# A change to a kernel

A Trainium2 kernel in raw Bass. Each change is traced through the code before it is run; then its result is given, and at the end why.

## The inputs

The reference program's inputs, by name, type and shape:

~~~text
L0_attn_x: float32 [4, 2048, 512]
L0_attn_norm_w: float32 [512]
L0_attn_in_proj_w: float32 [2320, 512]
L0_attn_conv_w: float32 [1280, 4]
L0_attn_conv_b: float32 [1280]
L0_attn_dt_bias: float32 [16]
L0_attn_A_log: float32 [16]
L0_attn_D: float32 [16]
L0_attn_gnorm_w: float32 [1024]
L0_attn_out_proj_w: float32 [512, 1024]
L0_ffn_w_router: float32 [512, 64]
L0_ffn_b_router: float32 [64]
L0_ffn_we_gate: float32 [64, 512, 256]
L0_ffn_we_up: float32 [64, 512, 256]
L0_ffn_we_down: float32 [64, 256, 512]
L0_ffn_ws_gate: float32 [512, 256]
L0_ffn_ws_up: float32 [512, 256]
L0_ffn_ws_down: float32 [256, 512]
L0_c: float32 [4, 512]
L0_wmod: float32 [512, 3072]
~~~

## The kernel

This version passes the check below. Parts that the changes do not touch are left out, as marked.

~~~python
import concourse.bass as bass
from concourse import mybir
from contextlib import ExitStack
FP32 = mybir.dt.float32
FP32R = mybir.dt.float32r
BF16 = mybir.dt.bfloat16
I32 = mybir.dt.int32
U32 = mybir.dt.uint32
ALU = mybir.AluOpType
ACT = mybir.ActivationFunctionType
AX = mybir.AxisListType
P = 128
BATCH, SEQ, DM = 4, 2048, 512
# ... lines 14 to 16 left out
KD = DM // P
DI = 1024
KI = DI // P
NH, HD = 16, 64
NE = 10
TAPS = 4
DIN = 2 * DI + 2 * P + NH
EXPERTS, TOPK, FF = 64, 8, 256
# ... lines 25 to 35 left out
ROW = DM + EXPERTS
KEY = 1 << 20
# ... lines 38 to 41 left out
NACC = 2
def wait_apart(eng, sem, value, passed):
    eng.wait_ge(sem, value)
    eng.sem_inc(passed, 1)
def at_least(eng, sem, value):
    if isinstance(value, int) and value <= 0:
        return
    eng.wait_ge(sem, value)
class Order:
    def __init__(self, eng, sem, per):
        self.eng, self.sem, self.per = eng, sem, per
    def begin(self, chunk):
        self.base, self.n = chunk * self.per, 0
    def mark(self, ins):
        ins.then_inc(self.sem, 1)
        self.n += 1
        return self.n
    def wait(self, n=None):
        self.eng.wait_ge(self.sem, self.base + (self.n if n is None else n))
    def wait_apart(self, passed):
        wait_apart(self.eng, self.sem, self.base + self.n, passed)
    def end(self):
        assert self.n == self.per, (self.n, self.per)
def program(nc, x, c_t, w_mod, w_in, conv_w, conv_b, dt_bias, a_log, d_skip, norm_w, gnorm_w,
# ... lines 66 to 73 left out
    with ExitStack() as top:
        sems = {}
        def sem(name):
            sems[name] = nc.alloc_semaphore(name=name)
            return sems[name]
        def tile(stack, name, shape, dt=FP32):
            return stack.enter_context(nc.sbuf_tensor(name, shape, dt))
        bank = [top.enter_context(nc.psum_tensor(f"bank{i}", [P, 1024], FP32)) for i in range(4)]
        def half(i):
            return bank[i // 2][:, (i % 2) * 512:(i % 2) * 512 + 512]
        ident = tile(top, "ident", [P, P])
        tri = tile(top, "tri", [P, P])
# ... lines 86 to 89 left out
        nbase = tile(top, "nbase", [P, EXPERTS])
        mixer(nc, top, sem, tile, bank, half, locals())
        passed = sems.pop("passed")
# ... lines 93 to 96 left out
        sems["passed"] = passed
        route_tables = tables(nc, top, sem, tile, bank, half, locals())
        ff = feed_forward(nc, top, tile)
        experts(nc, top, sem, tile, bank, half, locals(), route_tables, ff)
        combine(nc, top, sem, tile, bank, half, locals(), ff)
def mixer(nc, top, sem, tile, bank, half, env):
# ... lines 103 to 109 left out
    ident, tri, tri_strict, ones, iota_e, iota_p, nbase = (env[k] for k in (
        "ident", "tri", "tri_strict", "ones", "iota_e", "iota_p", "nbase"))
    with ExitStack() as ph:
        def sb(name, shape, dt=FP32):
            return tile(ph, name, shape, dt)
        mod = sb("mod", [P, 2, 5, DM])
        w_in = sb("w_in", [P, KD, DIN])
        w_out = sb("w_out", [P, KI, DM])
        conv_w = sb("conv_w", [P, NE, TAPS])
        conv_b = sb("conv_b", [P, NE])
        dt_bias = sb("dt_bias", [P, NH])
        a_neg = sb("a_neg", [P, NH])
        d_skip = sb("d_skip", [P, NH])
        norm_w = sb("norm_w", [P, KD])
        gnorm_w = sb("gnorm_w", [P, KI])
        w_router = sb("w_router", [P, KD, EXPERTS])
# ... lines 126 to 132 stand in the diff
        tri_bf = sb("tri_bf", [P, P], BF16)
        ones_bf = sb("ones_bf", [P, P], BF16)
        s_zero = sem("s_zero")
# ... lines 136 to 138 left out
        s_const = sem("s_const")
# ... lines 140 to 144 left out
        with ExitStack() as st:
# ... lines 146 to 161 left out
            with nc.Block() as block:
                @block.sync
                def _(sp):
# ... lines 165 to 172 left out
                    sp.dma_start(list_dram.rearrange("(p m j) a -> p m (j a)", p=P, m=LREP),
                                 pad_id[:].unsqueeze(1).to_broadcast([P, LREP, P])).then_inc(s_list, 16)
# ... lines 175 to 183 left out
                def _(pool):
                    nc.gpsimd.memset(ident[:], 0.0).then_inc(s_const, 1)
                    nc.gpsimd.memset(tri[:], 1.0).then_inc(s_const, 1)
                    nc.gpsimd.memset(tri_strict[:], 1.0).then_inc(s_const, 1)
                    nc.gpsimd.memset(ones[:], 1.0).then_inc(s_const, 1)
                    nc.gpsimd.memset(starts[:], 1.0).then_inc(s_const, 1)
                    nc.gpsimd.memset(ends[:], 1.0).then_inc(s_const, 1)
# ... lines 191 to 197 stand in the diff
                                            base=0, pattern=[[-1, P]], channel_multiplier=1).then_inc(s_const, 1)
                    nc.gpsimd.affine_select(out=tri[:], in_=tri[:], compare_op=ALU.is_ge, fill=0.0,
                                            base=0, pattern=[[1, P]], channel_multiplier=-1).then_inc(s_const, 1)
                    nc.gpsimd.affine_select(out=tri_strict[:], in_=tri_strict[:], compare_op=ALU.is_gt, fill=0.0,
                                            base=0, pattern=[[1, P]], channel_multiplier=-1).then_inc(s_const, 1)
                    nc.gpsimd.memset(starts[:].rearrange("p (b c) -> p b c", b=BATCH)[:, :, 0:1], 0.0).then_inc(s_const, 1)
                    nc.gpsimd.memset(ends[:].rearrange("p (b c) -> p b c", b=BATCH)[:, :, CPB - 1:CPB], 0.0).then_inc(s_const, 1)
# ... lines 205 to 218 left out
                    pool.wait_ge(s_const, 16)
                    nc.gpsimd.tensor_copy(tri_bf[:], tri_strict[:]).then_inc(s_const, 1)
                @block.scalar
                def _(act):
                    act.wait_ge(s_const, 8)
                    act.dma_start(h2_dram[TOKENS:TOKENS + P, :], zeros[:]).then_inc(s_zero, 16)
                    for dram in acc_dram:
                        act.dma_start(dram.rearrange("(p n) d -> p n d", p=P),
                                      zeros[:, 0:DM].unsqueeze(1).to_broadcast([P, TOKENS // P + 1, DM])).then_inc(s_zero, 16)
# ... lines 228 to 233 left out
                    for k in range(KD):
                        nc.scalar.activation(w_in[:, k, 0:DIN // 2], w_in[:, k, 0:DIN // 2], ACT.Copy,
                                             scale=norm_w[:, k:k + 1]).then_inc(s_act_set, 1)
                    for k in range(KI):
                        nc.scalar.activation(w_out[:, k, :], w_out[:, k, :], ACT.Copy,
                                             scale=gnorm_w[:, k:k + 1]).then_inc(s_act_set, 1)
# ... lines 240 to 250 left out
                def _(dve):
# ... lines 252 to 285 left out
                            dve.wait_ge(s_mod, n + 5)
                            nc.vector.tensor_tensor(row, mod_abs[:], mod_sign[:], ALU.mult).then_inc(s_mod, 1)
                            n += 6
# ... lines 289 to 294 stand in the diff
        st1 = sb("st1", [P, 6])
        mv1 = sb("mv1", [P, 2])
        ve1 = sb("ve1", [P, 1])
# ... lines 298 to 301 left out
        junk = sb("junk", [P, DI], mybir.dt.bfloat16)
        ssq = sb("ssq", [P, 1])
        rre = sb("rre", [P, 1])
# ... lines 305 to 314 stand in the diff
        sp_r = sb("sp_r", [P, NH])
        sp_s = sb("sp_s", [P, NH])
        sp_q = sb("sp_q", [P, NH])
        sp_p = sb("sp_p", [P, NH])
        sp_m = sb("sp_m", [P, NH])
        dt = sb("dt", [P, NH])
# ... lines 321 to 327 stand in the diff
        x1s = sb("x1s", [P, DI])
        x2s = sb("x2s", [P, DI])
        lm = sb("lm", [P, NH * P])
        tmp_s = sb("tmp_s", [P, DI])
        y = sb("y", [P, DI])
# ... lines 333 to 335 left out
        y_t = sb("y_t", [P, KI, P])
# ... lines 337 to 358 left out
        picked = sb("picked", [P, EXPERTS], BF16)
# ... lines 360 to 362 left out
        key = sb("key", [P, EXPERTS])
        kmax = sb("kmax", [P, 8])
        w_raw = sb("w_raw", [P, PARTS, WP])
        w_hi = sb("w_hi_m", [P, PARTS, WP], FP32R)
        pos = sb("pos", [P, 2, TOPK], I32)
        x_in = [sem("x_in0"), sem("x_in1")]
        x1_st = [sem("x1_st0"), sem("x1_st1")]
        h2_st = [sem("h2_st0"), sem("h2_st1")]
        list_st = [sem("list_st0"), sem("list_st1")]
        w_ld = [sem(f"w_ld{i}") for i in range(PARTS)]
# ... lines 373 to 379 stand in the diff
                 "hn2_done h2_half h2_done h2T_ps h2T_sb rt_ps rt_th sc_done picked_done rank_ps rank_done pos_done "
                 "dve_sp ln1_var ln1_rs ln2_var ln2_rs rr_var r2_var dve_e dve_f dve_b dve_t1 dve_t2 dve_l wd_done w_hi w_lo").split()
        S = {n: sem(n) for n in names}
# ... lines 383 to 387 left out
        def col(t, chunk):
            if isinstance(chunk, int):
                return t[:, chunk:chunk + 1]
            return t[:, bass.ds(chunk, 1)]
        def rows_of(dram, chunk):
# ... lines 393 to 398 stand in the diff
            return t.unsqueeze(2).to_broadcast([P, t.shape[1], w])
        def steps(eng, step, between={}):
            def one(s):
# ... lines 402 to 411 left out
        def split_hi(act, j, i):
            act.wait_ge(w_ld[i], 16 * (j + 1))
            nc.scalar.copy(w_hi[:, i, :], w_raw[:, i, :]).then_inc(S["w_hi"], 1)
        def split_lo(dve, j, i):
            dve.wait_ge(S["w_hi"], PARTS * j + i + 1)
            nc.vector.tensor_tensor(w_raw[:, i, :].bitcast(FP32R), w_raw[:, i, :],
                                    w_hi[:, i, :].bitcast(FP32), ALU.subtract).then_inc(S["w_lo"], 1)
# ... lines 419 to 426 left out
        with nc.Block() as block:
# ... lines 428 to 466 left out
            def _(pool):
# ... lines 468 to 529 left out
                for p in range(2):
                    pool.wait_ge(list_st[p], 16 * TOPK * NCH // 2)
            @block.scalar
            def _(act):
                def step(e, f, c, t, q, p, ws):
                    if ws is not None:
                        split_hi(act, ws, 0)
                    if c is not None:
                        act.wait_ge(S["dt_done"], c + 1)
# ... lines 539 to 544 left out
                        at_least(act, S["x1s_done"], c)
                        at_least(act, S["yadd_done"], c)
                        nc.scalar.copy(xt[:], bank[1][:]).then_inc(S["xt_sb"], 1)
                        act.wait_ge(S["small_sb"], c + 1)
                        at_least(act, S["yoff_sb"], c)
                        at_least(act, S["x2s_done"], c)
                        nc.scalar.activation(eacs[:], acs[:], ACT.Exp).then_inc(S["exps"], 1)
                        at_least(act, S["states_ps"], c)
# ... lines 553 to 599 stand in the diff
                        nc.scalar.activation(trt[:], half(4)[:, RT:RT + EXPERTS], ACT.Tanh, scale=0.5).then_inc(S["rt_th"], 1)
                    if e is not None:
# ... lines 602 to 604 left out
                    if f is not None:
                        act.wait_ge(S["dt_abs"], f + 1)
                        nc.scalar.activation(sp_u[:], sp_a[:], ACT.Exp, scale=-1.0).then_inc(S["dt_u"], 1)
# ... lines 608 to 635 stand in the diff
                def step(e, f, c, t, q, p, ws):
                    if c is not None:
                        pe.wait_ge(S["xbc_done"], c + 1)
                        at_least(pe, S["rank_done"], c - 1)
                        at_least(pe, S["yadd_done"], c)
                        for i in range(KI):
                            last = nc.tensor.transpose(bank[1][:, i * P:(i + 1) * P], xbc[:, p, i, :], ident[:])
                        last.then_inc(S["xtok_ps"], 1)
                        at_least(pe, S["yT_sb"], c)
                        pe.wait_ge(S["dt_done"], c + 1)
# ... lines 646 to 648 left out
                        nc.tensor.matmul(half(4)[:, 2 * P + NH:2 * P + 2 * NH], ones[:], dta[:], start=True, stop=True).then_inc(S["small_ps"], 1)
                        at_least(pe, S["x1_done"], c)
                        for j in range(2):
# ... lines 652 to 655 left out
                            for i in range(2):
                                at = j * DI + i * 512
                                last = nc.tensor.matmul(dst[:, i * 512:(i + 1) * 512], above[:], lm[:, at:at + 512], start=True, stop=True)
                            last.then_inc(S["rows_ps"], 1)
                    if f is not None:
                        pe.wait_ge(S["xr_done"], f + 1)
                        at_least(pe, S["gz_done"], 2 * f - 1)
                        for k in range(KD):
                            last = nc.tensor.transpose(half(0)[:, k * P:(k + 1) * P], xr[:, k * P:(k + 1) * P], ident[:])
# ... lines 665 to 681 stand in the diff
                        pe.wait_ge(S["h2_done"], t + 1)
                        pe.wait_ge(S["yT_sb"], t + 1)
                        for k in range(KD):
# ... lines 685 to 696 stand in the diff
                        pe.wait_ge(S["h2T_sb"], t + 1)
                        for k in range(KD):
                            last = nc.tensor.matmul(half(4)[:, RT:RT + EXPERTS], h2_t[:, k, :], w_router[:, k, :],
# ... lines 700 to 705 stand in the diff
                        for j in range(2):
# ... lines 707 to 725 stand in the diff
                        pe.wait_ge(S["y_done"], c + 1)
                        pe.wait_ge(S["state_done"], c + 1)
# ... lines 728 to 751 stand in the diff
                tt, ts, stt = nc.vector.tensor_tensor, nc.vector.tensor_scalar, nc.vector.scalar_tensor_tensor
                SERIES, SERIES_IN_ROUTE = 11, 9
                def softplus_series(f, n):
                    if f is None:
                        return
                    if n == 0:
                        dve.wait_ge(S["dt_u"], f + 1)
                        done = ts(sp_r[:], sp_u[:], 2.0, None, ALU.add)
                    else:
                        softplus.wait()
# ... lines 762 to 765 left out
                    elif n == 3:
                        done = tt(sp_q[:], sp_s[:], sp_s[:], ALU.mult)
                    elif n == 4:
                        done = ts(sp_p[:], sp_q[:], 1.0 / 15, 1.0 / 13, ALU.mult, ALU.add)
                    elif n == 5:
                        done = tt(sp_p[:], sp_p[:], sp_q[:], ALU.mult)
                    elif n > 5:
                        done = stt(out=sp_p[:], in0=sp_p[:], scalar=1.0 / (11, 9, 7, 5, 3)[n - 6], in1=sp_q[:],
# ... lines 774 to 779 stand in the diff
                        split_lo(dve, ws, 0)
# ... lines 781 to 787 stand in the diff
                        tt(acs[:, 2 * NH:3 * NH], acs[:, NH:2 * NH], acs[:, 0:NH], ALU.subtract).then_inc(S["small_sb"], 1)
                    if c is not None:
                        dve.wait_ge(S["xt_sb"], c + 1)
                        dve.wait_ge(S["dt_done"], c + 1)
                        at_least(dve, S["x2s_done"], c)
                        tt(heads(x1s[:]), heads(xt[:]), per_head(dt[:]), ALU.mult).then_inc(S["x1s_done"], 1)
# ... lines 794 to 808 stand in the diff
                        early.mark(nc.vector.bn_stats(st1[:], xin[:, p, :]))
                        at_least(dve, S["ln1_stat"], e)
                        early.wait_apart(passed)
                        early.mark(nc.vector.bn_aggr(mv1[:], st1[:]))
                        early.wait()
                        ts(ve1[:], mv1[:, 1:2], LN_EPS, None, ALU.add).then_inc(S["ln1_var"], 1)
                        early.end()
# ... lines 816 to 839 stand in the diff
                    if c is not None:
                        dve.wait_ge(S["yoff_ps"], c + 1)
                        at_least(dve, S["yT_ps"], c)
                        at_least(dve, S["ssq2_done"], c)
                        tt(heads(y[:]), heads(bank[3][:]), per_head(eacs[:, 0:NH]), ALU.mult).then_inc(S["yoff_sb"], 1)
                        dve.wait_ge(S["states_ps"], c + 1)
                        dve.wait_ge(S["tmps_done"], c + 1)
                        tt(state[:], tmp_s[:], bank[2][:], ALU.add).then_inc(S["state_done"], 1)
                    if c is not None:
                        dve.wait_ge(S["ydiag_ps"], c + 1)
                        dve.wait_ge(S["yoff_sb"], c + 1)
                        back.mark(tt(y[:], y[:], bank[1][:], ALU.add))
                        back.wait()
                        dve.wait_ge(S["xd_done"], c + 1)
# ... lines 854 to 860 stand in the diff
                        ts(sc[:], trt[:], 0.5, 0.5, ALU.mult, ALU.add).then_inc(S["sc_done"], 1)
                        dve.wait_ge(S["sc_done"], t + 1)
                        route.mark(tt(swb[:], sc[:], b_router[:], ALU.add))
                        series(0)
                        route.wait_apart(passed)
# ... lines 866 to 868 left out
                        route.wait()
                        route.mark(tt(gs[:], g8[:, :, 0], g8[:, :, 1], ALU.add))
                        series(1)
                        route.wait_apart(passed)
                        route.mark(nc.vector.max(out=gmax[:], in_=gs[:]))
                        series(2)
                        route.wait_apart(passed)
                        route.mark(nc.vector.max_index(out=gidx[:], in_max=gmax[:], in_values=gs[:]))
                        series(3)
                        route.wait()
                        route.mark(nc.vector.tensor_copy(gidf[:], gidx[:]))
                        series(4)
                        route.wait()
                        route.mark(tt(gcmp[:], iota_e[:, 0:GROUPS].unsqueeze(2).to_broadcast([P, GROUPS, TOPG]),
                                      gidf[:, 0:TOPG].unsqueeze(1).to_broadcast([P, GROUPS, TOPG]), ALU.is_equal))
                        route.wait()
                        route.mark(nc.vector.tensor_reduce(gmask[:], gcmp[:], AX.X, ALU.max))
                        series(5)
                        route.wait()
                        route.mark(tt(heads(ms[:], GROUPS, 8), heads(swb[:], GROUPS, 8), per_head(gmask[:], 8), ALU.mult))
                        route.wait_apart(passed)
# ... lines 890 to 898 left out
                        route.wait()
                        route.mark(nc.vector.tensor_reduce(wsum[:], wd[:], AX.X, ALU.add))
                        route.end()
                    if f is not None:
                        dve.wait_ge(S["conv_th"], f + 1)
                        stt(out=xbc[:, 1 - p, :, :].rearrange("p n t -> p (n t)"), in0=xbc[:, 1 - p, :, :].rearrange("p n t -> p (n t)"),
                            scalar=1.0, in1=acc[:].rearrange("p n t -> p (n t)"), op0=ALU.add, op1=ALU.mult).then_inc(S["xbc_done"], 1)
# ... lines 906 to 908 left out
                    if t is not None:
                        place.begin(t)
                        route.wait(13)
                        place.mark(ts(winv[:], wsum[:], 1e-20, None, ALU.add))
                        place.wait()
                        place.mark(nc.vector.reciprocal(winv[:], winv[:]))
                        place.wait()
                        at_least(dve, h2_st[1 - p], 16 * (t // 2))
                        ts(h2[:, 1 - p, DM:ROW], wd[:], winv[:], 0.5 * ROUTED_SCALE, ALU.mult, ALU.mult).then_inc(S["wd_done"], 1)
                    if f is not None:
                        softplus.wait()
                        softplus.end()
                        stt(out=sp_m[:], in0=sp_p[:], scalar=1.0, in1=sp_s[:], op0=ALU.add, op1=ALU.mult)
                        ts(sp_r[:], sp_x[:], 0.0, None, ALU.max).then_inc(S["dve_sp"], 1)
                        dve.wait_ge(S["dve_sp"], 2 * f + 1)
                        stt(out=dt[:], in0=sp_m[:], scalar=2.0, in1=sp_r[:], op0=ALU.mult, op1=ALU.add).then_inc(S["dve_sp"], 1)
                        dve.wait_ge(S["dve_sp"], 2 * f + 2)
                        at_least(dve, S["rows_ps"], 2 * f)
# ... lines 927 to 947 stand in the diff
                        dve.wait_ge(S["out_ps"], c + 1)
                        dve.wait_ge(S["xg_done"], c + 1)
# ... lines 950 to 952 left out
                        back.mark(stt(out=x1[:, p, :], in0=half(7), scalar=r2[:], in1=modrow(G_A, c), op0=ALU.mult, op1=ALU.mult))
                        back.wait()
                        tt(x1[:, p, :], x1[:, p, :], xg[:, p, :], ALU.add).then_inc(S["x1_done"], 1)
# ... lines 956 to 958 left out
                        back.wait_apart(passed)
                        back.mark(nc.vector.bn_aggr(mv2[:], st2[:]))
# ... lines 961 to 966 stand in the diff
    E = EXPERTS
    HB = NBLK // 2
# ... lines 969 to 971 left out
    with ExitStack() as st:
        def sb(name, shape, dt=FP32):
            return tile(st, name, shape, dt)
# ... lines 975 to 1001 left out
        with nc.Block() as block:
# ... lines 1003 to 1015 left out
            def _(dve):
                own = Order(dve, s_own, 0)
                own.begin(0)
                tt, ts = nc.vector.tensor_tensor, nc.vector.tensor_scalar
# ... lines 1020 to 1080 left out
        last = nc.tensor.matmul(acc, a, b, start=(i == 0), stop=(i == len(terms) - 1))
    return last
def feed_forward(nc, top, tile):
    def sb(name, shape, dt=FP32):
        return tile(top, name, shape, dt)
# ... lines 1086 to 1089 left out
WSLOTS = 3
def experts(nc, top, sem, tile, bank, half, env, tab, ff):
    ident, h2_dram, acc_dram = env["ident"], env["h2_dram"], env["acc_dram"]
    hi_dram, lo_dram = env["hi_dram"], env["lo_dram"]
    SLOTS, YSLOTS = 8, 4
    passed = env["sems"]["passed"]
# ... lines 1096 to 1099 left out
    with ExitStack() as st:
        def sb(name, shape, dt=FP32):
            return tile(st, name, shape, dt)
# ... lines 1103 to 1106 left out
        w_in = [sem(f"w_in{i}") for i in range(WSLOTS)]
# ... lines 1108 to 1110 left out
        S = {n: sem("e_" + n) for n in names}
# ... lines 1112 to 1128 left out
        with nc.Block() as block:
# ... lines 1130 to 1220 left out
            def _(act):
                def step(b, q):
# ... lines 1223 to 1238 left out
                    if valid(prev):
# ... lines 1240 to 1243 left out
                        nc.scalar.activation(y[:, r % YSLOTS, :], half(6 + r % 2), ACT.Copy,
                                             scale=xg_flat[:, bass.ds(e + (r * ROW + DM), 1)]).then_inc(S["y_sb"], 1)
# ... lines 1246 to 1274 left out
def combine(nc, top, sem, tile, bank, half, env, ff):
# ... lines 1276 to 1279 left out
    SLOTS = 4
    with ExitStack() as st:
        def sb(name, shape, dt=FP32):
            return tile(st, name, shape, dt)
# ... lines 1284 to 1286 left out
        acc = [sb(f"acc_c{i}", [P, SLOTS, DM]) for i in range(NACC)]
# ... lines 1288 to 1294 left out
        S = {n: sem("c_" + n) for n in names}
# ... lines 1296 to 1477 left out
~~~

## The check

Each version is built for the chip and then run in the instruction-level simulator with its race detector on. The run must end, and the outputs must be finite and agree with the reference within bounds. A version can fail by a data race, a semaphore race, a deadlock, NaN or inf, wrong values, a read of memory that it has not written, or a refusal by the build. The simulator fills memory that was never written with NaN and refuses most reads of bytes that still belong to an earlier tile.

## Change 1, to the kernel above

~~~diff
--- before.py
+++ after.py
@@ -126,7 +126,7 @@
         b_router = sb("b_router", [P, EXPERTS])
         starts = sb("starts", [P, NCH])
         ends = sb("ends", [P, NCH])
-        raw = sb("raw", [P, 2, NE, TAPS - 1 + P])
+        xn_t = sb("xn_t", [P, KD, TAPS - 1 + P])
         state = sb("state", [P, DI])
         tok_id = sb("tok_id", [P, 2], I32)
         zeros = sb("zeros", [P, ROW])
@@ -191,7 +191,7 @@
                     nc.gpsimd.memset(state[:], 0.0).then_inc(s_const, 1)
                     nc.gpsimd.memset(zeros[:], 0.0).then_inc(s_const, 1)
                     nc.gpsimd.memset(ones_bf[:], 1.0).then_inc(s_const, 1)
-                    nc.gpsimd.memset(raw[:], 0.0).then_inc(s_const, 1)
+                    nc.gpsimd.memset(xn_t[:], 0.0).then_inc(s_const, 1)
                     nc.gpsimd.memset(minus_half[:], -0.5).then_inc(s_const, 1)
                     pool.wait_ge(s_const, 11)
                     nc.gpsimd.affine_select(out=ident[:], in_=ident[:], compare_op=ALU.not_equal, fill=1.0,
@@ -289,6 +289,8 @@
                     dve.wait_ge(s_mod, n)
                     nc.vector.tensor_copy(mod_abs[:, 0:1], mod_row[:, 0, 0:1]).then_inc(s_setup, 1)
         RT = 3 * P
+        XGROUPS = 4
+        OLD = TAPS - 1
         passed = sem("passed")
         SH_A, SC_A, G_A, SH_B, SC_B = range(5)
         xin = sb("xin", [P, 2, DM])
@@ -305,10 +307,9 @@
         rr = sb("rr", [P, 1])
         xr = sb("xr", [P, DM])
         xg = sb("xg", [P, 2, DM])
-        xn_t = sb("xn_t", [P, KD, P])
         acc = sb("acc", [P, NE, P])
         xbc = sb("xbc", [P, 2, NE, P])
-        gz = sb("gz", [P, DI])
+        gz = sb("gz", [P, 2, DI])
         sp_x = sb("sp_x", [P, NH])
         sp_a = sb("sp_a", [P, NH])
         sp_u = sb("sp_u", [P, NH])
@@ -321,7 +322,6 @@
         dta = sb("dta", [P, NH])
         xt = sb("xt", [P, DI])
         btok = sb("btok", [P, P])
-        gm = sb("gm", [P, P])
         acs = sb("acs", [P, 3 * NH])
         eacs = sb("eacs", [P, 3 * NH])
         etk = sb("etk", [P, NH])
@@ -373,7 +373,7 @@
         w_st = [sem(f"w_st{i}") for i in range(PARTS)]
         s_mod2 = sem("s_mod2")
         names = ("ln1_stat hn_done h_half h_done ssq_done rr_done xr_done xg_half xg_done "
-                 "xnT_ps xnT_sb xbc_ps raw_sb carry tap0 conv_done conv_th xbc_done dt_raw dt_abs dt_u dt_done "
+                 "xnT_ps xnT_sb xbc_ps carry tap0 taps conv_th xbc_done dt_raw dt_abs dt_u dt_done "
                  "z_ps z_th gz_done xtok_ps xt_sb small_ps small_sb exps btok_sb etk_done rows_ps l_in "
                  "l_exp m_done x1s_done x2s_done tmps_done xd_done yoff_ps yoff_sb states_ps state_done "
                  "ydiag_ps yadd_done y_done ssq2_done r2_done yT_ps yT_sb out_ps x1_done ln2_stat "
@@ -393,6 +393,10 @@
             if isinstance(chunk, int):
                 return dram[chunk * P:(chunk + 1) * P, :]
             return dram[bass.ds(chunk * P, P), :]
+        def group(g):
+            return range(3 * g, min(3 * g + 3, NE))
+        def raw_of(i):
+            return half((1, 0, 6, 7)[i // 3])[:, i % 3 * (OLD + P):(i % 3 + 1) * (OLD + P)]
         def heads(t, n=NH, w=HD):
             return t.rearrange("p (h w) -> p h w", h=n)
         def per_head(t, w=HD):
@@ -553,47 +557,37 @@
                         nc.scalar.activation(btok[:], half(4)[:, P:2 * P], ACT.Copy, scale=col(ends, c)).then_inc(S["btok_sb"], 1)
                     if f is not None:
                         act.wait_ge(S["xnT_ps"], f + 1)
-                        at_least(act, S["z_ps"], 2 * f)
-                        nc.scalar.copy(xn_t[:].rearrange("p k t -> p (k t)"), half(0)).then_inc(S["xnT_sb"], 1)
+                        act.wait_ge(S["carry"], f + 1)
+                        nc.scalar.copy(xn_t[:, :, OLD:], half(0).rearrange("p (k t) -> p k t", k=KD)).then_inc(S["xnT_sb"], 1)
+                    if c is not None:
+                        for j in range(2):
+                            act.wait_ge(S["rows_ps"], 2 * c + j + 1)
+                            nc.scalar.activation(lm[:, j * DI:(j + 1) * DI], (bank[3] if j == 0 else bank[1])[:], ACT.Exp).then_inc(S["l_exp"], 1)
                     if t is not None:
                         act.wait_ge(S["ln2_stat"], t + 1)
                         at_least(act, S["h2_done"], t)
                         nc.scalar.activation(hn2[:], x1[:, 1 - p, :], ACT.Identity, bias=nm2[:], scale=rs2[:]).then_inc(S["hn2_done"], 1)
-                    if c is not None:
-                        for j in range(2):
-                            act.wait_ge(S["rows_ps"], 2 * c + j + 1)
-                            nc.scalar.activation(lm[:, j * DI:(j + 1) * DI], (bank[3] if j == 0 else bank[1])[:], ACT.Exp).then_inc(S["l_exp"], 1)
-                    def projections(g):
-                        act.wait_ge(S["xbc_ps"], 3 * f + g + 1)
-                        n = (4, 4, 2)[g]
-                        nc.scalar.copy(raw[:, 1 - p, 4 * g:4 * g + n, TAPS - 1:],
-                                       half(1 - g % 2)[:, 0:n * P].rearrange("p (n t) -> p n t", n=n)).then_inc(S["raw_sb"], 1)
                     def first_tap(g):
-                        act.wait_ge(S["raw_sb"], 3 * f + g + 1)
+                        act.wait_ge(S["xbc_ps"], XGROUPS * f + g + 1)
                         at_least(act, S["xbc_done"], f)
-                        for i in range(4 * g, min(4 * g + 4, NE)):
-                            last = nc.scalar.activation(acc[:, i, :], raw[:, 1 - p, i, 0:P], ACT.Identity,
+                        for i in group(g):
+                            last = nc.scalar.activation(acc[:, i, :], raw_of(i)[:, 0:P], ACT.Identity,
                                                         bias=conv_b[:, i:i + 1], scale=conv_w[:, i, 0:1])
                         last.then_inc(S["tap0"], 1)
                     if f is not None:
-                        act.wait_ge(S["carry"], f + 1)
-                        projections(0)
                         first_tap(0)
-                    if f is not None:
-                        projections(1)
                         first_tap(1)
                     if e is not None:
                         act.wait_ge(S["ln1_stat"], e + 1)
                         at_least(act, S["h_done"], e)
                         nc.scalar.activation(hn[:], xin[:, p, :], ACT.Identity, bias=nm1[:], scale=rs1[:]).then_inc(S["hn_done"], 1)
                     if f is not None:
-                        projections(2)
+                        first_tap(2)
+                        first_tap(3)
                     if t is not None:
                         act.wait_ge(S["h2T_ps"], t + 1)
                         at_least(act, S["rt_ps"], t)
                         nc.scalar.copy(h2_t[:].rearrange("p k t -> p (k t)"), half(5)).then_inc(S["h2T_sb"], 1)
-                    if f is not None:
-                        first_tap(2)
                     if t is not None:
                         act.wait_ge(S["rt_ps"], t + 1)
                         at_least(act, S["sc_done"], t)
@@ -608,28 +602,28 @@
                     if ws is not None:
                         split_hi(act, ws, 1)
                     if f is not None:
-                        act.wait_ge(S["conv_done"], f + 1)
+                        act.wait_ge(S["taps"], XGROUPS * (f + 1))
                         at_least(act, S["yoff_ps"], f - 1)
                         nc.scalar.activation(xbc[:, 1 - p, :, :], acc[:], ACT.Tanh).then_inc(S["conv_th"], 1)
                     if e is not None:
                         act.wait_ge(S["rr_done"], e + 1)
                         at_least(act, S["xnT_ps"], e)
                         nc.scalar.activation(xr[:], h[:], ACT.Copy, scale=rr[:]).then_inc(S["xr_done"], 1)
+                    if f is not None:
+                        act.wait_ge(S["z_ps"], 2 * f + 1)
+                        at_least(act, S["y_done"], f - 1)
+                        nc.scalar.activation(gz[:, 1 - p, 0:512], half(0), ACT.Tanh, scale=0.5).then_inc(S["z_th"], 1)
+                    if f is not None:
+                        act.wait_ge(S["z_ps"], 2 * f + 2)
+                        nc.scalar.activation(gz[:, 1 - p, 512:1024], half(1), ACT.Tanh, scale=0.5).then_inc(S["z_th"], 1)
+                    if c is not None:
+                        act.wait_ge(S["yT_ps"], c + 1)
+                        at_least(act, S["out_ps"], c)
+                        nc.scalar.copy(y_t[:].rearrange("p k t -> p (k t)"), bank[2][:]).then_inc(S["yT_sb"], 1)
                     if c is not None:
                         act.wait_ge(S["y_done"], c + 1)
                         at_least(act, S["r2_done"], c)
                         nc.scalar.activation(junk[:], y[:], ACT.Square, accum_out=ssq2[:]).then_inc(S["ssq2_done"], 1)
-                    if f is not None:
-                        act.wait_ge(S["z_ps"], 2 * f + 1)
-                        at_least(act, S["y_done"], f)
-                        nc.scalar.activation(gz[:, 0:512], half(0), ACT.Tanh, scale=0.5).then_inc(S["z_th"], 1)
-                    if f is not None:
-                        act.wait_ge(S["z_ps"], 2 * f + 2)
-                        nc.scalar.activation(gz[:, 512:1024], half(1), ACT.Tanh, scale=0.5).then_inc(S["z_th"], 1)
-                    if c is not None:
-                        act.wait_ge(S["yT_ps"], c + 1)
-                        at_least(act, S["out_ps"], c)
-                        nc.scalar.copy(y_t[:].rearrange("p k t -> p (k t)"), bank[2][:]).then_inc(S["yT_sb"], 1)
                 steps(act, step)
             @block.tensor
             def _(pe):
@@ -665,17 +659,17 @@
                         last.then_inc(S["xnT_ps"], 1)
                         pe.wait_ge(S["xnT_sb"], f + 1)
                         at_least(pe, S["gz_done"], 2 * f)
-                        for g in range(3):
-                            if g == 2:
-                                pe.wait_ge(S["raw_sb"], 3 * f + 1)
-                            for i in range((4, 4, 2)[g]):
-                                m = DI + (4 * g + i) * P
+                        for g in range(XGROUPS):
+                            if g == 2 and c is not None:
+                                pe.wait_ge(S["l_exp"], 2 * c + 1)
+                            for i in group(g):
+                                m = DI + i * P
                                 for k in range(KD):
-                                    last = nc.tensor.matmul(half(1 - g % 2)[:, i * P:(i + 1) * P], w_in[:, k, m:m + P],
+                                    last = nc.tensor.matmul(raw_of(i), w_in[:, k, m:m + P],
                                                             xn_t[:, k, :], start=(k == 0), stop=(k == KD - 1))
-                            if g == 2:
+                            if g == XGROUPS - 1:
                                 for k in range(KD):
-                                    last = nc.tensor.matmul(half(1)[:, 2 * P:2 * P + NH], xn_t[:, k, :],
+                                    last = nc.tensor.matmul(half(7)[:, 2 * P:2 * P + NH], xn_t[:, k, OLD:],
                                                             w_in[:, k, DIN - NH:DIN], start=(k == 0), stop=(k == KD - 1))
                             last.then_inc(S["xbc_ps"], 1)
                     if t is not None:
@@ -685,12 +679,6 @@
                             last = nc.tensor.transpose(half(5)[:, k * P:(k + 1) * P], h2[:, 1 - p, k * P:(k + 1) * P], ident[:])
                         last.then_inc(S["h2T_ps"], 1)
                     if c is not None:
-                        pe.wait_ge(S["l_exp"], 2 * c + 1)
-                        at_least(pe, S["state_done"], c)
-                        for j in range(2):
-                            last = nc.tensor.matmul(bank[3][:, j * 512:(j + 1) * 512], xbc[:, p, 9, :],
-                                                    state[:, j * 512:(j + 1) * 512], start=True, stop=True)
-                        last.then_inc(S["yoff_ps"], 1)
                         pe.wait_ge(S["btok_sb"], c + 1)
                         pe.wait_ge(S["small_sb"], c + 1)
                     if t is not None:
@@ -700,6 +688,13 @@
                                                     start=(k == 0), stop=(k == KD - 1))
                         last.then_inc(S["rt_ps"], 1)
                     if c is not None:
+                        pe.wait_ge(S["x1s_done"], c + 1)
+                        pe.wait_ge(S["m_done"], 2 * c + 2)
+                        for hh in range(NH):
+                            last = nc.tensor.matmul(bank[1][:, hh * HD:(hh + 1) * HD], lm[:, hh * P:(hh + 1) * P],
+                                                    x1s[:, hh * HD:(hh + 1) * HD], start=True, stop=True)
+                        last.then_inc(S["ydiag_ps"], 1)
+                    if c is not None:
                         if t is not None:
                             pe.wait_ge(S["rt_th"], t + 1)
                         pe.wait_ge(S["x2s_done"], c + 1)
@@ -707,19 +702,22 @@
                             last = nc.tensor.matmul(bank[2][:, j * 512:(j + 1) * 512], btok[:],
                                                     x2s[:, j * 512:(j + 1) * 512], start=True, stop=True)
                         last.then_inc(S["states_ps"], 1)
-                        pe.wait_ge(S["x1s_done"], c + 1)
-                        pe.wait_ge(S["m_done"], 2 * c + 2)
-                        for hh in range(NH):
-                            last = nc.tensor.matmul(bank[1][:, hh * HD:(hh + 1) * HD], lm[:, hh * P:(hh + 1) * P],
-                                                    x1s[:, hh * HD:(hh + 1) * HD], start=True, stop=True)
-                        last.then_inc(S["ydiag_ps"], 1)
+                    if c is not None:
+                        if f is None:
+                            pe.wait_ge(S["l_exp"], 2 * c + 1)
+                        else:
+                            pe.wait_ge(S["taps"], XGROUPS * (f + 1))
+                            pe.wait_ge(S["dt_raw"], f + 1)
+                        at_least(pe, S["state_done"], c)
+                        for j in range(2):
+                            last = nc.tensor.matmul(bank[3][:, j * 512:(j + 1) * 512], xbc[:, p, 9, :],
+                                                    state[:, j * 512:(j + 1) * 512], start=True, stop=True)
+                        last.then_inc(S["yoff_ps"], 1)
                     if f is not None:
                         for j in range(2):
-                            pe.wait_ge(S["raw_sb"], 3 * f + 2 + j)
-                            if j == 1:
-                                pe.wait_ge(S["dt_raw"], f + 1)
+                            pe.wait_ge(S["taps"], XGROUPS * f + 2 - j)
                             for k in range(KD):
-                                last = nc.tensor.matmul(half(j), xn_t[:, k, :], w_in[:, k, j * 512:(j + 1) * 512],
+                                last = nc.tensor.matmul(half(j), xn_t[:, k, OLD:], w_in[:, k, j * 512:(j + 1) * 512],
                                                         start=(k == 0), stop=(k == KD - 1))
                             last.then_inc(S["z_ps"], 1)
                     if c is not None:
@@ -728,24 +726,24 @@
                         for i in range(KI):
                             last = nc.tensor.transpose(bank[2][:, i * P:(i + 1) * P], y[:, i * P:(i + 1) * P], ident[:])
                         last.then_inc(S["yT_ps"], 1)
+                    if c is not None:
+                        pe.wait_ge(S["yT_sb"], c + 1)
+                        pe.wait_ge(S["yoff_sb"], c + 1)
+                        for i in range(KI):
+                            last = nc.tensor.matmul(half(7), y_t[:, i, :], w_out[:, i, :], start=(i == 0), stop=(i == KI - 1))
+                        last.then_inc(S["out_ps"], 1)
                     if t is not None:
                         pe.wait_ge(S["picked_done"], t + 1)
                         if c is not None:
                             pe.wait_ge(S["yadd_done"], c + 1)
                         nc.tensor.matmul(half(2)[:, 0:EXPERTS], tri_bf[:], picked[:], start=True, stop=True)
                         nc.tensor.matmul(half(2)[:, EXPERTS:2 * EXPERTS], ones_bf[:], picked[:], start=True, stop=True).then_inc(S["rank_ps"], 1)
-                    if c is not None:
-                        pe.wait_ge(S["yT_sb"], c + 1)
-                        pe.wait_ge(S["yoff_sb"], c + 1)
-                        for i in range(KI):
-                            last = nc.tensor.matmul(half(7), y_t[:, i, :], w_out[:, i, :], start=(i == 0), stop=(i == KI - 1))
-                        last.then_inc(S["out_ps"], 1)
                 steps(pe, step)
             @block.vector
             def _(dve):
                 early = Order(dve, S["dve_e"], 2)
                 softplus = Order(dve, S["dve_f"], 11)
-                conv = Order(dve, S["dve_l"], 4 * (TAPS - 1) - 1)
+                conv = Order(dve, S["dve_l"], 4 * (TAPS - 2))
                 back = Order(dve, S["dve_b"], 5)
                 route = Order(dve, S["dve_t1"], 13)
                 place = Order(dve, S["dve_t2"], 5)
@@ -774,6 +772,9 @@
                                    op0=ALU.add, op1=ALU.mult)
                     softplus.mark(done)
                 def step(e, f, c, t, q, p, ws):
+                    if f is not None:
+                        at_least(dve, S["z_ps"], 2 * f)
+                        ts(xn_t[:, :, 0:OLD], xn_t[:, :, P:P + OLD], col(starts, f), None, ALU.mult).then_inc(S["carry"], 1)
                     def series(n):
                         softplus_series(f, n)
                     if ws is not None:
@@ -781,7 +782,7 @@
                     if c is not None:
                         back.begin(c)
                         dve.wait_ge(S["small_ps"], c + 1)
-                        tt(gm[:], half(4)[:, 0:P], tri[:], ALU.mult)
+                        tt(half(4)[:, 0:P], half(4)[:, 0:P], tri[:], ALU.mult)
                         at_least(dve, S["exps"], c)
                         back.mark(nc.vector.tensor_copy(acs[:, 0:2 * NH], half(4)[:, 2 * P:2 * P + 2 * NH]))
                         back.wait()
@@ -794,15 +795,11 @@
                         dve.wait_ge(S["exps"], c + 1)
                         at_least(dve, S["tmps_done"], c)
                         ts(etk[:], eacs[:, NH:2 * NH], col(ends, c), None, ALU.mult).then_inc(S["etk_done"], 1)
-                    if f is not None:
-                        at_least(dve, S["raw_sb"], 3 * f)
-                        ts(raw[:, 1 - p, :, 0:TAPS - 1], raw[:, p, :, P:P + TAPS - 1], col(starts, f), None,
-                           ALU.mult).then_inc(S["carry"], 1)
                     if c is not None:
                         for j in range(2):
                             dve.wait_ge(S["l_exp"], 2 * c + j + 1)
                             tt(heads(lm[:, j * DI:(j + 1) * DI], 8, P), heads(lm[:, j * DI:(j + 1) * DI], 8, P),
-                               gm[:].unsqueeze(1).to_broadcast([P, 8, P]), ALU.mult).then_inc(S["m_done"], 1)
+                               half(4)[:, 0:P].unsqueeze(1).to_broadcast([P, 8, P]), ALU.mult).then_inc(S["m_done"], 1)
                     if e is not None:
                         early.begin(e)
                         dve.wait_ge(x_in[p], 16 * (e // 2 + 1))
@@ -816,24 +813,22 @@
                     if f is not None:
                         conv.begin(f)
                         for g in range(2):
-                            dve.wait_ge(S["raw_sb"], 3 * f + (1, 3)[g])
-                            dve.wait_ge(S["tap0"], 3 * f + (1, 3)[g])
-                            cuts = ((0, 2, 4), (4, 7, NE))[g]
                             for k in range(1, TAPS):
                                 for hf in range(2):
-                                    if k > 1:
-                                        conv.wait(2 * (TAPS - 1) * g + 2 * (k - 2) + hf + 1)
-                                    for i in range(cuts[hf], cuts[hf + 1]):
-                                        last = stt(out=acc[:, i, :], in0=raw[:, 1 - p, i, k:k + P], scalar=conv_w[:, i, k:k + 1],
+                                    if k == 1:
+                                        dve.wait_ge(S["tap0"], XGROUPS * f + 2 * g + hf + 1)
+                                    else:
+                                        conv.wait(2 * (TAPS - 2) * g + 2 * (k - 2) + hf + 1)
+                                    for i in group(2 * g + hf):
+                                        last = stt(out=acc[:, i, :], in0=raw_of(i)[:, k:k + P], scalar=conv_w[:, i, k:k + 1],
                                                    in1=acc[:, i, :], op0=ALU.mult, op1=ALU.add)
-                                    if (g, k, hf) == (1, TAPS - 1, 1):
-                                        last.then_inc(S["conv_done"], 1)
+                                    if k == TAPS - 1:
+                                        last.then_inc(S["taps"], 1)
                                     else:
                                         conv.mark(last)
-                            if g == 0:
+                            if g == 1:
                                 softplus.begin(f)
-                                dve.wait_ge(S["raw_sb"], 3 * f + 3)
-                                tt(sp_x[:], half(1)[:, 2 * P:2 * P + NH], dt_bias[:], ALU.add).then_inc(S["dt_raw"], 1)
+                                tt(sp_x[:], half(7)[:, 2 * P:2 * P + NH], dt_bias[:], ALU.add).then_inc(S["dt_raw"], 1)
                                 dve.wait_ge(S["dt_raw"], f + 1)
                                 stt(out=sp_a[:], in0=sp_x[:], scalar=-1.0, in1=sp_x[:], op0=ALU.mult, op1=ALU.max).then_inc(S["dt_abs"], 1)
                         conv.end()
@@ -854,7 +849,7 @@
                         tt(y[:], y[:], xt[:], ALU.add).then_inc(S["yadd_done"], 1)
                         dve.wait_ge(S["yadd_done"], c + 1)
                         dve.wait_ge(S["gz_done"], 2 * c + 2)
-                        tt(y[:], y[:], gz[:], ALU.mult).then_inc(S["y_done"], 1)
+                        tt(y[:], y[:], gz[:, p, :], ALU.mult).then_inc(S["y_done"], 1)
                     if t is not None:
                         route.begin(t)
                         dve.wait_ge(S["rt_th"], t + 1)
@@ -927,21 +922,8 @@
                         tt(dta[:], dt[:], a_neg[:], ALU.mult).then_inc(S["dt_done"], 1)
                         for j in range(2):
                             dve.wait_ge(S["z_th"], 2 * f + j + 1)
-                            stt(out=gz[:, j * 512:(j + 1) * 512], in0=gz[:, j * 512:(j + 1) * 512], scalar=1.0,
+                            stt(out=gz[:, 1 - p, j * 512:(j + 1) * 512], in0=gz[:, 1 - p, j * 512:(j + 1) * 512], scalar=1.0,
                                 in1=half(j), op0=ALU.add, op1=ALU.mult).then_inc(S["gz_done"], 1)
-                    if t is not None:
-                        dve.wait_ge(S["rank_ps"], t + 1)
-                        place.mark(stt(out=key[:], in0=half(2)[:, 0:EXPERTS], scalar=-1.0, in1=nbase[:], op0=ALU.mult, op1=ALU.add))
-                        tt(nbase[:], nbase[:], half(2)[:, EXPERTS:2 * EXPERTS], ALU.subtract).then_inc(S["rank_done"], 1)
-                        at_least(dve, list_st[1 - p], 16 * TOPK * (t // 2))
-                        ts(tok_id[:, 1 - p:2 - p], tok_id[:, 1 - p:2 - p], 2.0 * P, None, ALU.add)
-                        place.wait()
-                        place.mark(tt(key[:], key[:], picked[:], ALU.mult))
-                        place.wait_apart(passed)
-                        place.mark(nc.vector.max(out=kmax[:], in_=key[:]))
-                        place.wait()
-                        place.end()
-                        ts(pos[:, 1 - p, :], kmax[:], -1.0, float(KEY), ALU.mult, ALU.add).then_inc(S["pos_done"], 1)
                     if ws is not None:
                         split_lo(dve, ws, 1)
                     if c is not None:
@@ -961,6 +943,19 @@
                         back.wait()
                         back.end()
                         ts(ve2[:], mv2[:, 1:2], LN_EPS, None, ALU.add).then_inc(S["ln2_var"], 1)
+                    if t is not None:
+                        dve.wait_ge(S["rank_ps"], t + 1)
+                        place.mark(stt(out=key[:], in0=half(2)[:, 0:EXPERTS], scalar=-1.0, in1=nbase[:], op0=ALU.mult, op1=ALU.add))
+                        tt(nbase[:], nbase[:], half(2)[:, EXPERTS:2 * EXPERTS], ALU.subtract).then_inc(S["rank_done"], 1)
+                        at_least(dve, list_st[1 - p], 16 * TOPK * (t // 2))
+                        ts(tok_id[:, 1 - p:2 - p], tok_id[:, 1 - p:2 - p], 2.0 * P, None, ALU.add)
+                        place.wait()
+                        place.mark(tt(key[:], key[:], picked[:], ALU.mult))
+                        place.wait_apart(passed)
+                        place.mark(nc.vector.max(out=kmax[:], in_=key[:]))
+                        place.wait()
+                        place.end()
+                        ts(pos[:, 1 - p, :], kmax[:], -1.0, float(KEY), ALU.mult, ALU.add).then_inc(S["pos_done"], 1)
                 steps(dve, step)
 def tables(nc, top, sem, tile, bank, half, env):
     ident, tri, ones, nbase, list_dram = (env[k] for k in ("ident", "tri", "ones", "nbase", "list_dram"))
~~~

### Trace

1. Hunks in order.
 - `raw` goes; `xn_t` becomes `[P, KD, 131]`, with its memset.
 - `XGROUPS = 4`, `OLD = 3`; `gz` gets two slots; `gm` goes.
 - Names: `raw_sb` and `conv_done` go, `taps` comes.
 - `raw_of(i)` puts projections in `half(1)`, `half(0)`, `half(6)`, `half(7)`.
 - ScalarE: `xn_t` copy waits `carry`; `l_exp` moves ahead of `hn2`; four `first_tap`; `z_th` and `yT_sb` precede `ssq2`.
 - PE: four groups, dt into `half(7)`, order `rt_ps`, `ydiag_ps`, `states_ps`, `yoff_ps`, z, yT, out, rank.
 - DVE: carry moves to the step start, `gm` lives in `half(4)[:, 0:P]`, taps read PSUM, `conv` counts 8, rank block moves to the end.

2. Chunk relation. `xbc[:, 1 - p]` is written for f and `xbc[:, p]` read for c, so f = c+1, e = c+2, t = c-1. At the start f = 0 has no c; at the end e runs out first, then f, while c and t remain.

3. Shapes. Each `raw_of` is 131 columns; three take 393 of 512. Group 3 holds only i = 9, columns 0 to 130 of `half(7)`, and dt takes 256 to 271. Every output stays in one 2 KiB bank. Each k loop closes before the next `start`, so clearing the bank's written bits harms no open sum.

4. Is the carry ordered? `at_least(dve, S["z_ps"], 2 * f)` means PE has finished every read of `xn_t` for f-1. DVE then copies columns 128:131 to 0:3 times `starts`, and ScalarE waits `carry` f+1 before overwriting 3:131. PE waits `xnT_sb` f+1, after both writes. For f = 0 the memset supplies zeros. Projecting three old columns gives the old raw tail, zero at a batch start. This closes.

5. Do the PSUM projections overwrite something live? Groups 0 and 1 follow `gz_done` 2f. Groups 2 and 3 follow `l_exp` 2c+1, the ScalarE read of `bank[3]`; the rows written there followed `x1_done` c, which covers the earlier `half(7)`. With f = 0 no c exists and the bank is free. `yoff` waits `taps` 4(f+1) and `dt_raw` f+1 before reusing `bank[3]`. For z, j = 0 writes `half(0)`, group 1, after `taps` 4f+2; j = 1 writes `half(1)`, group 0, after 4f+1. Matched.

6. Count of `conv`. Marks fall at k = 1, 2 for two halves and two g: 8, equal to `4 * (TAPS - 2)`. For g = 0, k = 2 waits 1 and 2, and k = 3 waits 3 and 4; for g = 1 the waits are 5, 6 and 7, 8. `taps` gains 4 per f. `tap0` waits run 4f+1 to 4f+4, and dt in `half(7)` precedes `xbc_ps` 4f+4, which precedes `tap0` 4f+4. No count is off.

7. `gz` slots. `z_th` waits `y_done` f-1, meaning chunk f-2, last reader of that slot, is done. The reader takes slot p after `gz_done` 2c+2. Closed.

8. Is there a cycle? PE group 2 needs `l_exp`, which ScalarE issues after `xnT_sb` and before any tap. `ydiag` needs `m_done`, which precedes the DVE taps; `yoff` needs the taps, and DVE waits `yoff_ps` after issuing them. `z_th` precedes `yT_sb`, PE issues z before yT, and out precedes rank on both PE and DVE. `rank_done` c-1 is from the preceding step. No cycle appears in printed lines.

9. Operands. The in-place `tt(half(4)[:, 0:P], half(4)[:, 0:P], tri[:], ...)` has one PSUM input and writes fp32. The taps and the mask multiply each also take one PSUM input. The Trainium skill's PSUM page allows one per VectorE instruction.

10. Who else touches `half(4)` while the mask stays there? That page says two engines in one bank and quadrant collide even at disjoint columns. The ScalarE read for `btok` waits `small_sb`, after the mask write, and precedes `l_exp`, which the mask reads wait for. Those pairs close.

11. The router matmul writes `half(4)[:, RT:RT + EXPERTS]`, columns 384 to 447. Its waits are `btok_sb` c+1, `small_sb` c+1 and `h2T_sb` t+1. The mask reads in the `m_done` loop come later than `small_sb`, and PE waits `m_done` 2c+2 only after the router, at `ydiag`. Formerly those reads were of SBUF, so `small_sb` covered the bank. Does something else order them?

12. With e present: DVE issues the mask reads, then `early`, whose `ln1_var` leads to `ln1_stat`; ScalarE waits `ln1_stat` e+1 before `hn`, and the `h2T_sb` copy follows. The route from `ln1_var` to `ln1_stat` is in left-out lines, but the names and the wait fit it. So a middle trip, say c = 30, appears ordered.

13. With e absent, say c the last chunk: ScalarE runs `l_exp` twice, `hn2`, then the `h2T_ps` copy. None waits on DVE after the mask loop. PE comes through `h2_done`, `yT_sb` t+1 (preceding step), `btok_sb`, `small_sb`, `h2T_sb`. In the step before, with f present, `first_tap` waits only `xbc_ps` and the preceding `xbc_done`; PE groups wait only `l_exp`. No printed line makes the router follow `m_done`. The producer of `h2_done` is in left-out Pool lines, so an indirect edge cannot be excluded; nothing printed supplies one.

14. Timing alone probably separates them: `hn2`, the unseen h2 work, transposes and a copy precede the router. That is no ordering, so a detector working by semaphores would report the bank.

15. Ranking. Values, counts, allocation and progress hold up in the printed lines. The exposed place is the DVE mask read of `half(4)` against the router write in the drain steps. The likeliest failure is a PSUM bank conflict there; if the left-out lines order it, or the detector needs real overlap, the version would pass.

Verdict before the run: it fails with a data race (chance of passing: 45 in 100).

### Result

The version failed with a data race.

~~~text
PsumBankConflict: PSUM bank conflict (core 0): PE WRITE(bank2) and the earlier DVE READ(bank2) both use PSUM bank 4, partitions 0-31, and nothing orders them: the earlier instruction is DVE instruction #6511 and engine PE is only synchronized with DVE instructions through #6507.
Prior Instruction I-34282 : DVE TensorTensor wait:S[l_exp]>=126 out=[dt.float32@lm_set+1024:[[2048, 128], [1, 1024]]] in=[dt.float32@lm_set+1024:[[2048, 128], [1, 1024]], dt.float32@bank2_set:[[1024, 128], [0, 8], [1, 128]]] op=AluOpType.mult  update:S[m_done]++1
Current Instruction I-21419 :  PE Matmult wait:S[h2T_sb]>=62 out=[dt.float32@bank2_set+384:[[1024, 128], [1, 64]]] in=[dt.float32@w_router_set:[[256, 128], [1, 64]], dt.float32@h2_t_set:[[512, 128], [1, 128]]] start_tensor_calc=True stop_tensor_calc=False tile_size=(128, 128) tile_position=(0, 0) 
~~~

## Trying a fix

Steps 11 and 13 found this fault. `l_exp>=126` gives c = 62, j = 1, the second mask read; `h2T_sb>=62` gives t = 61. With `e` absent, PE is synchronized only through DVE #6507, while #6511 reads PSUM bank 4. The router needs `m_done` 2c+2, which also covers the later Tanh read of `trt`.

~~~diff
--- before.py
+++ after.py
@@ -682,4 +682,5 @@
                         pe.wait_ge(S["btok_sb"], c + 1)
                         pe.wait_ge(S["small_sb"], c + 1)
+                        pe.wait_ge(S["m_done"], 2 * c + 2)
                     if t is not None:
                         pe.wait_ge(S["h2T_sb"], t + 1)
~~~

Both mask reads complete before `m_done` reaches 2c+2, so the router and the Tanh after `rt_ps` follow them. DVE reaches those reads with projections and rows that PE issued earlier, and ScalarE issues both `l_exp` before the `h2T_ps` wait, so no cycle arises. No count or allocation changes. The remaining risk is a second conflict in the last steps, where `f` is also absent, or one in left-out lines. Chance of passing: 85 in 100.

The patched version passed the check.

The run confirms that ordering the router after the mask reads clears the conflict and ends without deadlock; the patched version was not run on a chip. The wait cures the fault and keeps the PSUM mask: the overlaps it removes are those of the router, and of the Tanh after it, with the mask reads, which the rule forbids. The later `m_done` wait is now redundant. "Tanh read of `trt`" is wrong: Tanh reads `half(4)` and writes `trt`.

## Why change 1 failed

The rule, from the Trainium skill's PSUM page and the message, is that two engines' accesses to one bank and quadrant must be ordered, even at disjoint columns. Before the change the multiplies read `gm` in SBUF, and DVE's last reads of the bank before the router preceded `small_sb`. On a chip an overlap raises `PSUM_COLLISION` and can corrupt the read; whether the two overlap in time is not run.

The trace in hindsight. Steps 11 and 13 decided it: step 11 found the pair and the missing `m_done` wait, and step 13 found that it opens when e is absent. The failing step is step 13's "step before, with f present".

One statement is false. Step 13: "PE groups wait only `l_exp`". The loop follows `xnT_sb` f+1 and `gz_done` 2f, and `l_exp` is waited only at g == 2. None of these follows the mask reads, so the finding stands.

Step 12 rested on the left-out `ln1_stat` lines, and step 13 left the `h2_done` producer open. The message settles that no such edge ordered this pair. Step 14's timing is a guess and was not run.

To carry over. When a change moves a reused operand from an SBUF tile into PSUM, list every other engine's access to that bank in the same quadrants, disjoint columns included, and check that each is ordered against the operand's writes and reads, also in drain steps where a stage and its waits drop out.
